# A change to a kernel

A Trainium2 kernel in Tile. Each change is traced through the code before it is run; then its result is given, and at the end why.

## The inputs

The reference program's inputs, by name, type and shape:

~~~text
L0_attn_x: float32 [16, 256, 128]
L0_attn_Wq: float32 [1024, 128]
L0_attn_Wk: float32 [256, 128]
L0_attn_Wv: float32 [256, 128]
L0_attn_Wo: float32 [128, 1024]
L0_attn_qA: float32 [8, 128]
L0_attn_qB: float32 [1024, 8]
L0_attn_kA: float32 [8, 128]
L0_attn_kB: float32 [256, 8]
L0_attn_vA: float32 [8, 128]
L0_attn_vB: float32 [256, 8]
L0_attn_oA: float32 [8, 1024]
L0_attn_oB: float32 [128, 8]
L0_ffn_router_w: float32 [8, 128]
L0_ffn_router_b: float32 [8]
L0_ffn_lang_w: float32 [4, 128]
L0_ffn_lang_b: float32 [4]
L0_ffn_w1: float32 [8, 128, 512]
L0_ffn_b1: float32 [8, 512]
L0_ffn_w2: float32 [8, 512, 128]
L0_ffn_b2: float32 [8, 128]
L1_attn_W_qkv: float32 [128, 384]
L1_attn_b_qkv: float32 [384]
L1_attn_W_out: float32 [128, 128]
L1_attn_b_out: float32 [128]
L1_ffn_gw: float32 [128, 32]
L1_ffn_gb: float32 [32]
L1_ffn_w1: float32 [32, 128, 64]
L1_ffn_b1: float32 [32, 64]
L1_ffn_w3: float32 [32, 128, 64]
L1_ffn_b3: float32 [32, 64]
L1_ffn_w2: float32 [32, 64, 128]
L1_ffn_b2: float32 [32, 128]
L1_ffn_sw1: float32 [128, 128]
L1_ffn_sb1: float32 [128]
L1_ffn_sw3: float32 [128, 128]
L1_ffn_sb3: float32 [128]
L1_ffn_sw2: float32 [128, 128]
L1_ffn_sb2: float32 [128]
~~~

## The kernel

This version passes the check below. Parts that the changes do not touch are left out, as marked.

~~~python
import math
from contextlib import ExitStack
import concourse.bass as bass
import concourse.tile as tile
from concourse import mybir
from concourse.ap import dram_disjoint_views
from concourse._compat import with_exitstack
F32 = mybir.dt.float32
F32R = mybir.dt.float32r
BF16 = mybir.dt.bfloat16
I32 = mybir.dt.int32
U32 = mybir.dt.uint32
AF = mybir.ActivationFunctionType
ALU = mybir.AluOpType
AX = mybir.AxisListType
PSUM = bass.MemoryType.PSUM
SP = mybir.EngineType.SP
P = 128
NB = 16
NT = 32
T = NT * P
D = 128
EPS = 1e-5
HQ, HKV, HD = 16, 4, 64
# ... lines 25 to 29 left out
GROUPS = ((0, 14), (14, 16))
WD = 2 * P + D + 2
def bc(ap, shape):
    return ap.to_broadcast(shape)
LAT = {"PE": 0.2, "ACT": 0.13, "DVE": 0.13, "POOL": 0.08, "SP": 2.3}
STICK = 8.0
TO = {"PE": 0.15, "POOL": 0.1, "SP": 0.6}
class View:
    def __init__(self, buf, chain, shape, dtype, region):
        self.buf, self.chain, self.shape = buf, chain, tuple(shape)
        self.dtype, self.region = dtype, region
    def _then(self, step, shape, dtype=None, region=None):
        return View(self.buf, self.chain + (step,), shape, dtype or self.dtype,
                    region or self.region)
    def __getitem__(self, idx):
        idx = idx if isinstance(idx, tuple) else (idx,)
        shape, axis, spans = [], 0, []
        for i in idx:
            if i is None:
                shape.append(1)
                continue
            n = self.shape[axis]
            if isinstance(i, int):
                spans.append((i, i + 1))
            else:
                lo, hi, st = i.indices(n)
                spans.append((lo, hi))
                shape.append((hi - lo + st - 1) // st)
            axis += 1
        shape += self.shape[axis:]
# ... lines 60 to 64 left out
    def rearrange(self, pat, **kw):
        left, right = (s.strip() for s in pat.split("->"))
        size, axis, tok = dict(kw), 0, left.replace("(", " ( ").replace(")", " ) ").split()
        k = 0
        while k < len(tok):
            n = self.shape[axis]
            if tok[k] == "(":
                e = tok.index(")", k)
                names = tok[k + 1:e]
                free = [m for m in names if m not in size]
                for m in names:
                    if m in size:
                        n //= size[m]
                for m in free:
                    size[m] = n
                k = e
            else:
                size[tok[k]] = n
            k += 1
            axis += 1
        shape, grp = [], None
        for m in right.replace("(", " ( ").replace(")", " ) ").split():
            if m == "(":
                grp = 1
            elif m == ")":
                shape.append(grp)
                grp = None
            elif grp is None:
                shape.append(size[m])
            else:
                grp *= size[m]
        return self._then(lambda a: a.rearrange(pat, **kw), shape)
    def bitcast(self, dt):
        return self._then(lambda a: a.bitcast(dt), self.shape, dt)
    def to_broadcast(self, shape):
        return self._then(lambda a: a.to_broadcast(shape), shape)
    def get(self):
        a = self.buf.get()
        for f in self.chain:
            a = f(a)
        return a
    def free(self):
        n = 1
        for s in self.shape[1:]:
            n *= s
        return n
class Buf:
    def __init__(self, tag, cap, psum, shape, dtype):
        self.tag, self.cap, self.psum, self.shape, self.dtype = tag, cap, psum, shape, dtype
        self.slot = None
        self.real, self.first, self.users = None, None, []
        self.acc = {"r": [], "w": [], "c": []}
        self.view = View(self, (), shape, dtype, tuple((0, n) for n in (tuple(shape) + (1,))[:2]))
# ... lines 118 to 135 left out
def _overlap(a, b):
    return all(x[0] < y[1] and y[0] < x[1] for x, y in zip(a, b))
class Program:
    def __init__(self):
        self.ops, self.t, self.bufs, self.gate = [], 0.0, [], None
    def at(self, t):
        self.t = t
    def buf(self, shape, dtype, tag=None, cap=1, psum=False):
        b = Buf(tag, cap, psum, shape, dtype)
        if not psum:
            self.bufs.append(b)
        return b.view
    def token(self, tag=None, cap=1):
        return Buf(tag, cap, False, (1, 1), None).view
    def add(self, eng, dur, fn, reads=(), writes=(), shared=(), lat=None):
        op = Op()
        op.eng, op.dur, op.fn = eng, dur, fn
# ... lines 153 to 156 left out
        if self.gate is not None:
            op.preds[self.gate] = -1
        for kind, views in (("r", reads), ("w", writes), ("c", shared)):
            for v in views:
                b = v.buf
                hits = {"r": "wc", "w": "rwc", "c": "rw"}[kind]
                for h in hits:
                    for reg, o in b.acc[h]:
                        if o is not op and _overlap(reg, v.region):
                            raw = kind == "r" or h == "c"
                            op.preds[o] = max(op.preds.get(o, 0), 1 if raw else 0)
        for kind, views in (("r", reads), ("w", writes), ("c", shared)):
            for v in views:
                b = v.buf
                if kind == "w":
                    for h in "rwc":
                        b.acc[h] = [z for z in b.acc[h]
                                    if not (z[0][0][0] >= v.region[0][0]
                                            and z[0][0][1] <= v.region[0][1]
                                            and z[0][1][0] >= v.region[1][0]
                                            and z[0][1][1] <= v.region[1][1])]
                b.acc[kind].append((v.region, op))
                if not b.users or b.users[-1] is not op:
                    b.users.append(op)
                if b.tag is not None:
                    if b.first is None:
                        b.first = op
                        op.allocs.append(b)
                    elif b.first is not op:
                        op.preds.setdefault(b.first, -1)
        for o, raw in op.preds.items():
            o.succs.append((op, raw))
        op.left = len(op.preds)
        op.ready = 0.0
        self.ops.append(op)
        return op
    @staticmethod
    def wait(o, eng, raw):
        if raw < 0:
            return 0.0
        if o.eng == eng:
            if eng == "SP":
                return o.lat
            return o.lat if raw and eng != "PE" else 0.0
        return o.lat + TO.get(eng, 0.0)
    def order(self):
        avail, free, slots, queue = {}, {}, {}, {}
        for op in sorted(self.ops, key=lambda o: (o.prio, o.idx)):
            for b in op.allocs:
                if not b.psum:
                    queue.setdefault(b.tag, []).append(b)
        for q in queue.values():
            q.reverse()
        for op in self.ops:
            avail.setdefault(op.eng, [])
            free[op.eng] = 0.0
            if op.left == 0:
                avail[op.eng].append(op)
        freed = {}
        banks = {k: None for k in range(8)}
        def released(b, eng):
            if b is None:
                return 0.0
            if id(b) in freed:
                return freed[id(b)]
            t = 0.0
            for u in b.users:
                if u.start is None:
                    return None
                t = max(t, u.end + self.wait(u, eng, 0))
            freed[id(b)] = t
            return t
# ... lines 229 to 232 left out
        while len(done) < n:
            best = None
            for e, ops in avail.items():
                lo, cand = None, []
                for op in ops:
# ... lines 238 to 261 left out
                    if op.tbl not in (None, table):
                        t += max(1.3, STICK - (t - since))
                    cand.append((t, op))
                    if lo is None or t < lo:
                        lo = t
# ... lines 267 to 288 left out
            for b in op.allocs:
                if b.psum:
                    banks[b.slot] = b
                else:
                    slots[b.tag].append(b)
                    queue[b.tag].pop()
            for s, raw in op.succs:
                s.ready = max(s.ready, op.end + self.wait(op, s.eng, raw))
                s.left -= 1
                if s.left == 0:
                    avail[s.eng].append(s)
            done.append(op)
        return sorted(done, key=lambda o: (o.start, o.idx))
    def place(self):
        cells = []
        bufs = [b for b in self.bufs if b.users]
        for b in bufs:
            b.t0 = min(u.start for u in b.users)
            b.t1 = max(u.end + u.lat for u in b.users) + 0.5
            b.n = 1
            for s in b.shape[1:]:
                b.n *= s
            b.n = -(-b.n // 8) * 8
        for b in sorted(bufs, key=lambda b: (-b.n, b.t0)):
            kind = b.dtype if b.dtype in (BF16, F32R) else F32
            fit = [c for c in cells if c[1] == kind
                   and all(o.t1 <= b.t0 or b.t1 <= o.t0 for o in c[2])]
            cell = min(fit, key=lambda c: (c[0], min(abs(o.t1 - b.t0) for o in c[2])), default=None)
            if cell is None:
                cell = [b.n, kind, []]
                cells.append(cell)
            cell[2].append(b)
        return cells
    def run(self, sbp, banks):
        order = self.order()
        for op in order:
            for b in op.allocs:
                if b.psum:
                    b.slot = banks[b.slot]
        for k, (n, kind, bufs) in enumerate(self.place()):
            t = sbp.tile([P, n], kind, name=f"cell{k}", tag=f"cell{k}")
            for b in bufs:
                b.slot = t
        for op in order:
            op.fn()
def _views(x, acc):
    if isinstance(x, View):
        acc.append(x)
def _val(x):
    return x.get() if isinstance(x, View) else x
class Engine:
    def __init__(self, prog, name, real):
        self.prog, self.name, self.real = prog, name, real
    def __getattr__(self, fn):
        def call(*args, **kw):
            outs, ins = [], []
            k0 = 0
            also = kw.pop("also", ())
            if "out" in kw:
                _views(kw["out"], outs)
            elif args:
                _views(args[0], outs)
                k0 = 1
            if "accum_out" in kw:
                _views(kw["accum_out"], outs)
            for x in args[k0:]:
                _views(x, ins)
            for k, x in kw.items():
                if k not in ("out", "accum_out"):
                    _views(x, ins)
            dur = cost(self.name, fn, args, kw, outs, ins)
            real = getattr(self.real, fn)
            op = self.prog.add(
                self.name, dur,
                lambda: real(*[_val(x) for x in args], **{k: _val(x) for k, x in kw.items()}),
                ins, outs, also)
            if fn == "activation":
                op.tbl = args[2]
            return op
        return call
def cost(eng, fn, args, kw, outs, ins):
# ... lines 370 to 383 left out
    if eng == "ACT":
        t = 0.051 + n / 1200 + (0.0 if psum else 0.042)
        return t + 0.094 * isinstance(kw.get("bias"), View) + 0.093 * ("accum_out" in kw)
    if eng == "DVE":
        if fn == "reciprocal":
# ... lines 389 to 401 left out
def mk_kernel(ctx, tc, a, out, stop=None):
    nc = tc.nc
    pg = Program()
    V, A, G, PE, S = (Engine(pg, n, e) for n, e in (
        ("DVE", nc.vector), ("ACT", nc.scalar), ("POOL", nc.gpsimd), ("PE", nc.tensor),
        ("SP", nc.sync)))
    sbp = ctx.enter_context(tc.tile_pool(name="sb", bufs=1))
    psp = ctx.enter_context(tc.tile_pool(name="ps", bufs=1, space=PSUM))
    TL0 = 0
    PBUFS = {"s": (0, 1, 2), "t": (3,), "m": (4, 5), "av": (6, 7),
             "s1": (0, 1, 2, 3), "e1": (0, 1, 2, 3), "m1": (4, 5), "av1": (6, 7)}
    banks = [psp.tile([P, 512], F32, name=f"bank{k}", tag=f"bank{k}") for k in range(8)]
    O0 = {"ln": -18, "kv": -17, "ktr": -14, "q0": -15, "q1": -9, "qtr0": -7.5, "qtr1": 0, "dq": 1,
          "s": -4, "mx": -0.5, "ex": 2.5, "t": 0, "cp": -1, "av": 2, "rd": 0, "nrm": -5, "out": 6, "rt": 2}
    O1 = {"ga": -18, "ln": -21, "qkv": -26, "st": -17, "m": -12, "q2": 4, "e": 6, "av": 14, "o": 33,
          "rt": 34}
    CPV = (0, 2, 4, 5, 6, 8, 10, 12, 14, 15)
    def sb(shape, name, bufs=3, dt=F32):
        return pg.buf(shape, dt, name, bufs)
    def keep(shape, name, dt=F32):
        return pg.buf(shape, dt)
    def bank(tag, shape):
        v = pg.buf([P, 512], F32, tag, PBUFS[tag], True)
        k = 1
        for s in shape:
            k *= s
        v = v[:, :k]
        if len(shape) == 2:
            v = v.rearrange("p (a b) -> p a b", a=shape[0])
        elif len(shape) == 3:
            v = v.rearrange("p (a b c) -> p a b c", a=shape[0], b=shape[1])
        return v
    def dma(dst, src, reads=(), writes=(), shared=()):
        outs, ins = [], []
        _views(dst, outs)
        _views(src, ins)
        n = (outs or ins)[0]
        byt = 4 * n.free() * n.shape[0]
        return pg.add("SP", 0.46, lambda: nc.sync.dma_start(_val(dst), _val(src)),
                      ins + list(reads), outs + list(writes), shared, 2.3 + byt / 3.6e5)
    def load(name, shape, src, dt=F32):
        t = keep(shape, name, dt)
        dma(t, src)
        return t
    ident = load("ident", [P, P], a["c_ident"])
    x_sb = keep([P, NT, D], "x_sb")
    xin = a["x"].rearrange("(t p) d -> p t d", p=P)
    dma(x_sb[:, 0:2, :], xin[:, 0:2, :])
    def lt(name, shape, src):
        t = sb(shape, name, 1)
        dma(t, src)
        return t
    wq = lt("wq", [P, 1024], a["wqT"])
# ... lines 455 to 460 left out
    vb = lt("vb", [8, 256], a["vBT"])
    cq = load("cq", [P, 2, HD], a["c_cq"])
    sq = load("sq", [P, 2, HD], a["c_sq"])
    ck = load("ck", [P, 2, HD], a["c_ck"])
    sk = load("sk", [P, 2, HD], a["c_sk"])
    ob = lt("ob", [8, P], a["oBT"])
    oa = lt("oa", [8, 1024], a["oA"])
    wo = load("wo", [P, 8, D], a["woT"])
    for c in range(1, 16):
        dma(x_sb[:, 2 * c : 2 * c + 2, :], xin[:, 2 * c : 2 * c + 2, :])
    upf = lt("upf", [P, P], a["c_upper"])
    iota = load("iota", [P, 40], a["c_iota"])
# ... lines 473 to 479 left out
    V.memset(zero, 0.0)
    def layer_norm(src, n, tag, bufs=2):
        st = sb([P, n, 6], "st" + tag)
        mv = sb([P, n, 2], "mv" + tag)
        rs = sb([P, n], "rs" + tag)
        h = sb([P, n, D], tag, bufs)
        for i in range(n):
            V.bn_stats(st[:, i, :], src[:, i, :])
        for i in range(n):
            V.bn_aggr(mv[:, i, :], st[:, i, :])
        G.tensor_scalar(rs, mv[:, :, 1], EPS, None, ALU.add)
        G.tensor_tensor(rs, rs, half[:, 0:n], ALU.pow)
        for i in range(n):
            V.tensor_scalar(h[:, i, :], src[:, i, :], mv[:, i, 0:1], rs[:, i : i + 1],
                            ALU.subtract, ALU.mult)
        return h
    def transposed(h, n, tag, also=()):
        pt = bank(tag, [n, P])
        for i in range(n):
            PE.transpose(pt[:, i, :], h[:, i, :], ident, also=also)
        return pt
    def split_T(h, tag, bk="m"):
        hi = sb([P, 2, P], tag + "h", 2, F32R)
        lo = sb([P, 2, P], tag + "l", 2, F32R)
        pt = transposed(h, 2, bk, [hi, lo])
        A.copy(hi, pt)
        V.tensor_tensor(lo, pt, hi.bitcast(F32), ALU.subtract)
        return hi, lo
    def split_w(w, shape, name):
        hi, lo = keep(shape, name + "h", F32R), keep(shape, name + "l", F32R)
        A.copy(hi, w)
        V.tensor_tensor(lo, w, hi.bitcast(F32), ALU.subtract)
        return hi, lo
    def route_common(gr, ix, tabs, t0, n, h, bk):
# ... lines 514 to 527 left out
            lhs = [ones] * i + [upper] * (i < n)
            for m, w in enumerate(lhs):
                PE.matmul(rk[:, i, :], w, mk[:, m, :], start=(m == 0), stop=(m == len(lhs) - 1))
        pf = sb([P, n, Ek], "pf" + sfx, 2)
        V.tensor_tensor(pf, rk[:, 0:n, :], bc(carry[:, None, :], [P, n, Ek]), ALU.add)
        V.tensor_tensor(carry, rk[:, n, :], carry, ALU.add)
        V.tensor_tensor(oh, oh, bc(pf[:, :, None, :], [P, n, Kk, Ek]), ALU.mult)
        pr = posf_all[:, t0 : t0 + n, :]
        V.tensor_reduce(pr, oh, AX.X, ALU.add)
        V.tensor_copy(pos_all[:, t0 : t0 + n, :], pr)
        def scatter(m, i, k):
            off, src = pos_all[:, t0 + i, k : k + 1], h[:, i, :]
            pg.add("POOL", 1.04, lambda: nc.gpsimd.indirect_dma_start(
                out=gr.xv[m], out_offset=bass.IndirectOffsetOnAxis(ap=off.get(), axis=0),
                in_=src.get(), in_offset=None), [src, off], [], [gr.xt], 2.5)
        for i in range(n):
            for k in range(Kk):
                scatter((t0 + i - gr.t0) * Kk + k, i, k)
    class Group:
        def __init__(self, n, lay, b0, b1, Ek, Kk, SLk):
            self.b0, self.b1, self.t0, self.t1 = b0, b1, 2 * b0, 2 * b1
            tok = 256 * (b1 - b0)
            self.E, self.K, self.SL, self.R = Ek, Kk, SLk, tok + SLk
            self.S = tok * Kk // SLk + Ek - 1
            self.sfx = f"{lay}"
            rows = (Ek + 1) * self.R
            self.xb = nc.dram_tensor(f"xb{lay}{n}", [rows, D], F32, kind="Internal").ap()
            self.yb = nc.dram_tensor(f"yb{lay}{n}", [self.S * SLk, D], F32, kind="Internal").ap()
            self.nx = (self.t1 - self.t0) * Kk
            self.xv = dram_disjoint_views(self.xb, self.nx + 1)
            self.xt, self.yt = pg.token(), pg.token()
            self.base, self.carry = keep([P, Ek], "base"), keep([P, Ek], "carry")
            for t in (self.base, self.carry):
                V.tensor_scalar(t, iota[:, 0:Ek], float(self.R), float(SLk), ALU.mult, ALU.add)
            pad = self.xv[self.nx].rearrange("(e r) d -> e r d", e=Ek + 1)[:, 0:SLk, :]
            dma(pad.rearrange("e (p i) d -> p e (i d)", p=P),
                bc(zero[:, None, : SLk // P * D], [P, Ek + 1, SLk // P * D]), shared=[self.xt])
    G0 = [Group(n, 0, b0, b1, E0, K0, SL0) for n, (b0, b1) in enumerate(GROUPS)]
    pos0 = keep([P, NT, K0], "pos0", I32)
    posf0 = keep([P, NT, K0], "posf0")
    ixf0 = keep([P, NT, K0], "ixf0")
    tabs0 = (pos0, posf0, ixf0)
    wgt0 = keep([P, NT, K0], "wgt0")
    rw = load("rw", [P, 12], a["rw"])
    rb = load("rb", [P, 12], a["rb"])
    rdd = [nc.dram_tensor(f"rdd{i}", [4, 256], F32, kind="Internal").ap() for i in range(8)]
    rdt = [pg.token() for i in range(8)]
    for c in range(2):
        lp = bank("m", [512])
        PE.matmul(lp, qa, qb[:, c * 512 : (c + 1) * 512], start=True, stop=True)
        sl = wq[:, c * 512 : (c + 1) * 512]
        V.scalar_tensor_tensor(sl, lp, 2.0, sl, ALU.mult, ALU.add)
    lp = bank("m", [512])
    PE.matmul(lp[:, 0:256], ka, kb, start=True, stop=True)
    PE.matmul(lp[:, 256:512], va_, vb, start=True, stop=True)
    V.scalar_tensor_tensor(wkv, lp, 2.0, wkv, ALU.mult, ALU.add)
    wkvh, wkvl = split_w(wkv, [P, 512], "wkv")
    wqh, wql = split_w(wq, [P, 1024], "wq")
    for c in range(2):
        lp = bank("m", [4, P])
        for j in range(4):
            jj = 4 * c + j
            PE.matmul(lp[:, j, :], oa[:, jj * P : (jj + 1) * P], ob, start=True, stop=True)
        wc = wo[:, 4 * c : 4 * c + 4, :]
        V.scalar_tensor_tensor(wc, lp, 2.0, wc, ALU.mult, ALU.add)
    def rope(src, nh, ct, st, i, key):
        t1 = sb([P, nh, HD], "t1" + key, 2)
        t2 = sb([P, nh, HD], "t2" + key, 2)
        V.tensor_tensor(t1, src, bc(ct[:, i, None, :], [P, nh, HD]), ALU.mult)
        V.tensor_tensor(t2[:, :, 0:32], src[:, :, 32:64],
                        bc(st[:, i, None, 0:32], [P, nh, 32]), ALU.mult)
        V.tensor_tensor(t2[:, :, 32:64], src[:, :, 0:32],
                        bc(st[:, i, None, 32:64], [P, nh, 32]), ALU.mult)
        return t1, t2
    def proj(hi, lo, i, wh, wl, c0, n):
        pq = bank("m", [n])
        cs = slice(c0, c0 + n)
        PE.matmul(pq, hi[:, i, :], wh[:, cs], start=True, stop=False)
        PE.matmul(pq, lo[:, i, :], wh[:, cs], start=False, stop=False)
        PE.matmul(pq, hi[:, i, :], wl[:, cs], start=False, stop=True)
        return pq
    def l0_qkv(b):
        def step(name, k=0.0):
            pg.at(TL0 + HQ * b + O0[name] + k)
        xb = x_sb[:, 2 * b : 2 * b + 2, :]
        step("ln")
        h = layer_norm(xb, 2, "h")
        hi, lo = split_T(h, "hT")
        vt = sb([P, 2, 256], "VT", 2)
        KH = sb([P, HKV, 256], "KH", 2, F32R)
        KL = sb([P, HKV, 256], "KL", 2, F32R)
        T1 = [sb([P, 8, 256], "T1", 4, F32R) for _ in range(2)]
        ks = {}
        for i in range(2):
            step("kv", i)
            pk = proj(hi, lo, i, wkvh, wkvl, 0, 512)
            A.copy(vt[:, i, :], pk[:, 256:512])
            t1, t2 = rope(pk[:, 0:256].rearrange("p (h d) -> p h d", h=HKV), HKV, ck, sk, i, "k")
            G.tensor_tensor(t1, t1, t2, ALU.add)
            kb_ = bc(t1[:, :, None, :], [P, HKV, 2, HD])
            kh = sb([P, HKV, 2, HD], "kh", 2)
            kl = sb([P, HKV, 2, HD], "kl", 2)
            A.copy(kh.bitcast(F32R), kb_)
            G.tensor_tensor(kl, kb_, kh, ALU.subtract)
            ks[0, i], ks[1, i] = kh, kl
        for w, dst in ((0, KH), (1, KL)):
            for c in range(2):
                step("ktr", 2 * w + c)
                pt = bank("m", [2, 2, P])
                for hh in range(2):
                    for i in range(2):
                        PE.transpose(pt[:, hh, i, :], ks[w, i][:, 2 * c + hh, :, :]
                                     .rearrange("p a b -> p (a b)"), ident)
                A.copy(dst[:, 2 * c : 2 * c + 2, :], pt.rearrange("p a b c -> p a (b c)"))
        for c in range(2):
            qs = []
            for i in range(2):
                step(f"q{c}", i)
                pq = proj(hi, lo, i, wqh, wql, c * 512, 512)
                t1, t2 = rope(pq.rearrange("p (h d) -> p h d", h=8), 8, cq, sq, i, "q")
                q = sb([P, 8, 2, HD], f"qs{i}", 2)
                G.tensor_tensor(q[:, :, 0, :].bitcast(F32R), t1, t2, ALU.add)
                G.tensor_tensor(t1, t1, q[:, :, 0, :], ALU.subtract)
                G.tensor_tensor(q[:, :, 1, :], t1, t2, ALU.add)
                qs.append(q)
            for d in range(4):
                step(f"qtr{c}", d * O0["dq"])
                pt = bank("m", [2, 2, P])
                for hh in range(2):
                    for i in range(2):
                        PE.transpose(pt[:, hh, i, :], qs[i][:, 2 * d + hh, :, :]
                                     .rearrange("p a b -> p (a b)"), ident)
                A.copy(T1[c][:, 2 * d : 2 * d + 2, :], pt.rearrange("p a b c -> p a (b c)"))
        return T1, KH, KL, vt
    def l0_heads(b, T1, KH, KL, vt):
        ao = sb([P, 8, 256], "ao", 2)
        for g in range(HKV):
            av = bank("av", [2, 256])
            den = sb([P, 2, 4], "den")
            for j in range(2):
                pts = []
                for e in range(2):
                    h = 4 * g + 2 * j + e
                    pg.at(TL0 + HQ * b + h + O0["s"])
                    sp = bank("s", [2, 256])
                    for i in range(2):
                        lh = T1[h // 8][:, h % 8, i * P : (i + 1) * P]
                        PE.matmul(sp[:, i, :], lh, KH[:, g, :], start=True, stop=False)
                        PE.matmul(sp[:, i, :], lh, KL[:, g, :], start=False, stop=True)
                    nm = sb([P, 2], "nm", 4)
                    pg.at(TL0 + HQ * b + h + O0["mx"])
                    V.tensor_reduce(nm, sp, AX.X, ALU.max, negate=True)
                    pr = sb([P, 2, 256], "pr", 3)
                    pg.at(TL0 + HQ * b + h + O0["ex"])
                    for i in range(2):
                        A.activation(pr[:, i, :], sp[:, i, :], AF.Exp, bias=nm[:, i : i + 1],
                                     accum_out=den[:, i, h % 4 : h % 4 + 1])
                    tp = bank("t", [2, 256])
                    pg.at(TL0 + HQ * b + h + O0["t"])
                    for kt in range(2):
                        for i in range(2):
                            PE.transpose(tp[:, kt, i * P : (i + 1) * P],
                                         pr[:, i, kt * P : (kt + 1) * P], ident)
                    pt = sb([P, 2, 256], "pt", 4)
                    pg.at(TL0 + HQ * b + h + O0["cp"])
                    if h % 16 in CPV:
                        V.tensor_copy(pt, tp)
                    else:
                        A.copy(pt, tp)
                    pts.append(pt)
                pg.at(TL0 + HQ * b + h + O0["av"])
                for kt in range(2):
                    for e in range(2):
                        PE.matmul(av[64 * e : 64 * e + 64, j, :], vt[:, kt, g * HD : (g + 1) * HD],
                                  pts[e][:, kt, :], start=(kt == 0), stop=(kt == 1))
            rd = sb([P, 2, 4], "rd")
            pg.at(TL0 + HQ * b + 4 * g + 3 + O0["rd"])
            V.reciprocal(rd, den)
            rt = bank("m", [256])
            for i in range(2):
                PE.transpose(rt[0:4, i * P : (i + 1) * P], rd[:, i, :], ident)
            r4 = sb([4, 256], "r4")
            A.copy(r4, rt[0:4, :])
            n = (b * HKV + g) % 8
            dv = rdd[n]
            dma(dv, r4, writes=[rdt[n]])
            bcn = sb([P, 2, 256], "bcn", 3)
            for s in range(2):
                dma(bcn[64 * s : 64 * s + 64, :, :],
                    bass.AP(dv.tensor, dv.offset + s * 256, [[0, 64], [512, 2], [1, 256]]),
                    reads=[rdt[n]])
            pg.at(TL0 + HQ * b + 4 * g + 3 + O0["nrm"])
            V.tensor_tensor(ao[:, 2 * g : 2 * g + 2, :], av, bcn, ALU.mult)
        xb = x_sb[:, 2 * b : 2 * b + 2, :]
        pg.at(TL0 + HQ * b + 15 + O0["out"])
        po = bank("m", [2, D])
        for i in range(2):
            for j in range(7, -1, -1):
                PE.matmul(po[:, i, :], ao[:, j, i * P : (i + 1) * P], wo[:, j, :],
                          start=(j == 7), stop=(j == 0))
        V.tensor_tensor(xb, po, xb, ALU.add)
    def route0(gr, t0, n):
        h = layer_norm(x_sb[:, t0 : t0 + n, :], n, "h2", 2)
        pt = transposed(h, n, "m")
        hT = sb([P, n, P], "h2T", 2)
        A.copy(hT, pt)
        lg = bank("m", [n, 12])
        for i in range(n):
            PE.matmul(lg[:, i, :], hT[:, i, :], rw, start=True, stop=True)
        L = sb([P, n, 12], "L")
        V.tensor_tensor(L, lg, bc(rb[:, None, :], [P, n, 12]), ALU.add)
        m4 = sb([P, n], "m4")
        V.tensor_reduce(m4, L[:, :, 8:12], AX.X, ALU.max, negate=True)
        e4 = sb([P, n, 4], "e4")
        V.tensor_tensor(e4, L[:, :, 8:12], bc(m4[:, :, None], [P, n, 4]), ALU.add)
        A.activation(e4, e4, AF.Exp)
        s4 = sb([P, n], "s4")
        V.tensor_reduce(s4, e4, AX.X, ALU.add)
        V.reciprocal(s4, s4)
        lp5 = sb([P, n, 5], "lp5")
        V.memset(lp5[:, :, 4:5], 0.0)
        V.tensor_tensor(lp5[:, :, 0:4], e4, bc(s4[:, :, None], [P, n, 4]), ALU.mult)
        ew = sb([P, n, 4], "ew")
        V.tensor_tensor(ew, lp5[:, :, 0:4], lp5[:, :, 1:5], ALU.add)
        L2 = sb([P, n, 8], "L2")
        for q in range(2):
            V.scalar_tensor_tensor(L2[:, :, 4 * q : 4 * q + 4], ew, 0.1,
                                   L[:, :, 4 * q : 4 * q + 4], ALU.mult, ALU.add)
        m8 = sb([P, n], "m8")
        V.tensor_reduce(m8, L2, AX.X, ALU.max, negate=True)
        e8 = sb([P, n, 8], "e8")
# ... lines 759 to 775 left out
    ORDER = [("L0", 0), ("M0", 0), ("L1", 0), ("M0", 1), ("L1", 1), ("M1", 0), ("D1", 1)]
    def l0():
        q = l0_qkv(0)
        n = 0
        for b in range(NB):
# ... lines 781 to 783 left out
            if b == G0[n].b1:
                n += 1
            pg.at(TL0 + HQ * b + 15 + O0["rt"])
            if b % 2 == 1:
                route0(G0[n], 2 * b - 2, 4)
# ... lines 789 to 793 left out
    if stop == "a0":
        dma(out.rearrange("(t p) d -> p t d", p=P), x_sb)
        with nc.allow_low_precision("x"), tc.manual_schedule():
            pg.run(sbp, banks)
        return
    def slot_table(gr):
# ... lines 800 to 803 left out
        cnt = sb([P, Ek], "cnt" + sfx, 1)
        V.tensor_tensor(cnt, carry, basev, ALU.subtract)
        V.tensor_scalar(cnt, cnt, float(SLk - 1), None, ALU.add)
        ci = sb([P, Ek], "ci" + sfx, 1, I32)
# ... lines 808 to 815 left out
        st = sb([P, Ek], "sta" + sfx, 1)
        V.tensor_tensor(st, cum, nt, ALU.subtract)
        dl = sb([P, Ek], "dl" + sfx, 1)
        V.scalar_tensor_tensor(dl, cum, float(SLk), carry, ALU.mult, ALU.subtract)
        tab = sb([P, ng, 2], "tab" + sfx, 1)
        cmp = sb([P, ng, Ek], "cmp" + sfx, 1)
# ... lines 822 to 838 left out
        V.tensor_scalar(ev, ev, float(Ek * Rk), None, ALU.add)
        V.tensor_tensor(tab[:, :, 0], ev, bv, ALU.subtract)
        tp = bank("m", [ng, 128])
        for g in range(ng):
            PE.transpose(tp[0:2, g, :], tab[:, g, :], ident)
        ti = sb([2, ng * P], "ti" + sfx, 1, I32)
        V.tensor_copy(ti, tp[0:2].rearrange("p a b -> p (a b)"))
        t1 = sb([1, ng * P], "tr" + sfx, 1, I32)
        dma(t1, ti[1:2, :])
        return (ti, t1), dl
    def y_positions(gr, tabs, dl):
        Ek, Kk, t0, t1, sfx = gr.E, gr.K, gr.t0, gr.t1, gr.sfx
        pos_all, posf_all, ixf_all = tabs
        for c in range(t0, t1, 256 // Ek // Kk):
            ce = min(t1, c + 256 // Ek // Kk)
            CH = (ce - c) * Kk
            sl = lambda t: t[:, c:ce, :].rearrange("p t k -> p (t k)")
# ... lines 856 to 862 left out
    def slot_regs(rows, s, n, lim):
        tok, box = pg.token("regs", 2), {}
        def read():
            box["v"] = [nc.values_load_multi_w_load_instructions(
                t.get()[0:1, s : s + n], engines=[SP], min_val=0, max_val=lim[r],
                skip_runtime_bounds_check_because="slot tables are bounded by construction")[1]
                for r, t in enumerate(rows)]
        pg.add("SP", 0.1 * n, read, list(rows), [tok], lat=0.1)
        return tok, box
    def gather(dst, src, off, ytok):
        pg.add("POOL", 1.04, lambda: nc.gpsimd.indirect_dma_start(
            out=dst.get(), out_offset=None, in_=src,
            in_offset=bass.IndirectOffsetOnAxis(ap=off.get(), axis=0)), [off, ytok], [dst],
            lat=2.5)
    GRP = 8
    def slot0(gr, s, tok, box):
# ... lines 879 to 889 left out
        w1l = sb([P, F0], "w1l", 2, F32R)
        A.copy(w1h, wt[:, 0:F0])
        V.tensor_tensor(w1l, wt[:, 0:F0], w1h.bitcast(F32), ALU.subtract)
        hi, lo = split_T(xg, "xT")
        hT = sb([P, 4, 256], "hTT", 2)
        for c in range(2):
            pu = bank("s", [2, 256])
            for m in range(2):
                cs = slice((2 * c + m) * P, (2 * c + m + 1) * P)
                PE.matmul(pu[:, m, :], w1h[:, cs], hi, start=True, stop=False)
                PE.matmul(pu[:, m, :], w1h[:, cs], lo, start=False, stop=False)
# ... lines 901 to 905 left out
        py = bank("av", [2, D])
# ... lines 907 to 911 left out
        V.tensor_tensor(yg, py, bc(wt[:, None, 2 * F0 + 4 : W0], [P, 2, D]), ALU.add)
        dma(gr.yb[s * SL0 : (s + 1) * SL0, :].rearrange("(p i) d -> p i d", p=P), yg,
            shared=[gr.yt])
    def moe0(gr):
        pg.at(gr.tm)
        rows, dl = slot_table(gr)
        for s in range(gr.S):
            if s % GRP == 0:
                pg.at(gr.tm + 1.5 * s)
                tok, box = slot_regs(rows, s, min(GRP, gr.S - s), (E0 * gr.R, E0 - 1))
            slot0(gr, s, tok, box)
        pg.at(gr.tm + 3)
        y_positions(gr, tabs0, dl)
# ... lines 925 to 939 left out
    bql = sb([1, 384], "bql", 1, F32R)
    A.copy(bqh, bq)
    V.tensor_tensor(bql, bq, bqh.bitcast(F32), ALU.subtract)
    on1 = keep([1, P], "on1", F32R)
    V.memset(on1.bitcast(F32), 1.0)
# ... lines 945 to 948 left out
    NBUF = 3
    QS, KS, VS = [], [], []
    for n in range(NBUF):
        for lst, nm_ in ((QS, "QS"), (KS, "KS"), (VS, "VS")):
            t = keep([P, 2, H1, 32], f"{nm_}{n}")
            G.memset(t, 0.0)
            lst.append(t)
        G.memset(KS[n][:, :, :, 0:1], 1.0)
        G.memset(KS[n][:, :, :, 25:26], 1.0)
        G.memset(VS[n][:, :, :, 8:9], math.sqrt(D))
    def stackT(src, dst):
        dst = dst if isinstance(dst, list) else [dst, dst]
        for c in range(2):
            pt = bank("m1", [2, 2, P])
            for gg in range(2):
                g = 2 * c + gg
                for i in range(2):
                    PE.transpose(pt[:, gg, i, :], src[:, i, 4 * g : 4 * g + 4, :]
                                 .rearrange("p a b -> p (a b)"), ident, also=[dst[c]])
            yield c, pt
    def stack_q(src, tag):
        dst = sb([P, 4, 256], tag, 2, F32R)
        for c, pt in stackT(src, dst):
            A.copy(dst[:, 2 * c : 2 * c + 2, :], pt.rearrange("p a b c -> p a (b c)"))
        return dst
    KD, NKD = [], 2
    for n in range(NKD):
        KD.append([keep([P, 2, 4, 256], "KD", F32R) for _ in range(2)])
        for t in KD[n]:
            for g in range(2):
                G.memset(t[:, g].bitcast(F32), 0.0)
    def stack_k(src, dst):
        for c, pt in stackT(src, dst):
            for j in range(4):
                rs = slice(32 * j, 32 * j + 32)
                A.copy(dst[c][rs, :, j, :], pt[rs].rearrange("p a b c -> p a (b c)"))
    def l1_pre(B1, g0, b):
        xb = x_sb[:, 2 * b : 2 * b + 2, :]
        qs, ks, vs = QS[b % NBUF], KS[b % NBUF], VS[b % NBUF]
        for i in range(2):
            for k in range(K0):
# ... lines 990 to 997 left out
        for i in range(2):
            pq = bank("m1", [384])
            PE.matmul(pq, hi[:, i, :], wqkh, start=True, stop=False, also=[qs, ks, vs])
            PE.matmul(pq, lo[:, i, :], wqkh, start=False, stop=False)
            PE.matmul(pq, hi[:, i, :], wqkl, start=False, stop=False)
# ... lines 1003 to 1006 left out
            for o in (1, 17):
                A.copy(qs[:, i, :, o : o + 8].bitcast(F32R), q)
            V.tensor_tensor(qs[:, i, :, 9:17], q, qs[:, i, :, 1:9], ALU.subtract)
            for o in (1, 9):
                A.copy(ks[:, i, :, o : o + 8].bitcast(F32R), k)
            V.tensor_tensor(ks[:, i, :, 17:25], k, ks[:, i, :, 1:9], ALU.subtract)
            A.copy(vs[:, i, :, 0:8], v)
        pg.at(B1 + 16 * (b - g0.b0) + O1["st"])
        kd = KD[b % NKD]
        stack_k(ks, kd)
        return kd, stack_q(qs, "qT")
    def l1_heads(B1, b, kd, qT):
        xb = x_sb[:, 2 * b : 2 * b + 2, :]
        qs, vs = QS[b % NBUF], VS[b % NBUF]
        nm = sb([P, 2, H1], "nm1", 2)
        for g in range(4):
# ... lines 1023 to 1031 left out
        pg.at(B1 + 16 * b + O1["q2"])
        V.tensor_copy(qs[:, :, :, 0].bitcast(F32R), nm)
        V.tensor_tensor(qs[:, :, :, 25], nm, qs[:, :, :, 0], ALU.subtract)
        qT2 = stack_q(qs, "qT2")
        if b + NBUF < NB:
            V.memset(qs[:, :, :, 0:1], 0.0)
            V.memset(qs[:, :, :, 25:26], 0.0)
        avs = sb([P, 4, 256], "avs", 2)
        for g in range(4):
# ... lines 1041 to 1043 left out
            for j in range(4):
# ... lines 1045 to 1050 left out
                A.activation(pt, sp, AF.Exp)
                pts.append(pt)
            pg.at(B1 + 16 * b + O1["av"] + 4 * g + 3)
            for kt in range(2):
# ... lines 1055 to 1057 left out
            if g % 2 == 1:
                A.copy(avs[:, g - 1 : g + 1, :], av)
        pg.at(B1 + 16 * b + O1["o"])
        o = sb([P, 2, H1, D1], "o1", 2)
        for i in range(2):
            pt = bank("m1", [H1, 32])
            for g in range(4):
                PE.transpose(pt[:, 4 * g : 4 * g + 4, :].rearrange("p a b -> p (a b)"),
                             avs[:, g, i * P : (i + 1) * P], ident)
            rd = sb([P, H1], "rd1")
            V.reciprocal(rd, pt[:, :, 8])
            V.tensor_tensor(o[:, i], pt[:, :, 0:8], bc(rd[:, :, None], [P, H1, D1]), ALU.mult)
        pt = bank("m1", [2, P])
        for i in range(2):
            PE.transpose(pt[:, i, :], o[:, i].rearrange("p a b -> p (a b)"), ident)
        oT = sb([P, 2, P], "oT", 2)
        A.copy(oT, pt)
        xo = sb([P, 2, D], "xo", 2)
        G.tensor_tensor(xo, xb, bc(bout[:, None, :], [P, 2, D]), ALU.add)
# ... lines 1077 to 1080 left out
    def route1(gr, t0, n):
        h = layer_norm(x_sb[:, t0 : t0 + n, :], n, "h4", 2)
        pt = transposed(h, n, "m1")
        hT = h4T[t0 // n]
        A.copy(hT, pt)
        lg = bank("m1", [n, E1])
        for i in range(n):
            PE.matmul(lg[:, i, :], hT[:, i, :], gw, start=True, stop=True)
        L = sb([P, n, E1], "L1")
        V.tensor_tensor(L, lg, bc(gb[:, None, :], [P, n, E1]), ALU.add)
        m = sb([P, n], "mm1")
        V.tensor_reduce(m, L, AX.X, ALU.max, negate=True)
# ... lines 1093 to 1115 left out
        V.tensor_tensor(gk, bc(iota[:, None, 0:8, None], [P, n, 8, 4]),
                        bc(gf[:, :, None, :], [P, n, 8, 4]), ALU.is_equal)
        kp = sb([P, n, 8], "kp1")
        V.tensor_reduce(kp, gk, AX.X, ALU.add)
        V.tensor_scalar(kp, kp, 2.0, -1.0, ALU.mult, ALU.add)
        ms = sb([P, n, E1], "ms1", 2)
        V.tensor_tensor(ms.rearrange("p i (g c) -> p (i g) c", c=4), s4,
                        bc(kp.rearrange("p i g -> p (i g)")[:, :, None], [P, n * 8, 4]), ALU.min)
        v8 = sb([P, n, 8], "v81")
        ix = sb([P, n, 8], "ix1", 3, U32)
# ... lines 1126 to 1140 left out
    NH = 4
    HH = []
    for n in range(NH):
        t = keep([65, 256], f"HH{n}")
        V.memset(t, 1.0)
        HH.append(t)
    sw1 = load("sw1", [P, P], a["sw1"])
    sw3 = load("sw3", [P, P], a["sw3"])
# ... lines 1149 to 1168 left out
    def shared(tm, c):
        pg.at(tm)
        gt = shared_hidden(c)
        xb = x_sb[:, 4 * c : 4 * c + 4, :]
        po = bank("m", [4, D])
        for i in range(4):
            PE.matmul(po[:, i, :], gt[:, i, :], sw2, start=True, stop=True)
        V.tensor_tensor(xb, po, xb, ALU.add)
    cwd = nc.dram_tensor("cwd", [E1, (NT - TD0) * P], F32, kind="Internal").ap()
    cwt = pg.token()
    def dense1(tm, step):
        n4 = (NT - TD0) // 4
        pg.at(tm)
        po, hidden, cts = [], [], []
        for c in range(n4):
            pt = bank("m", [4, P])
            for i in range(4):
                PE.transpose(pt[0:E1, i, :], cw[:, 4 * c + i, :], ident)
            ct = sb([E1, 4, P], f"ct{c}", 1)
            A.copy(ct, pt[0:E1])
            dma(cwd[:, c * 512 : (c + 1) * 512], ct.rearrange("p a b -> p (a b)"), shared=[cwt])
            cts.append(ct)
        for c in range(n4):
            gt = shared_hidden(TD0 // 4 + c)
            pc = bank("t", [512])
            po.append(pc)
            PE.matmul(pc, sw2, gt.rearrange("p a b -> p (a b)"), start=True, stop=False)
            PE.matmul(pc, b2d, cts[c].rearrange("p a b -> p (a b)"), start=False, stop=False)
        for q in range(E1 // 2):
            pg.at(tm + step * (q + 1))
            wt = sb([P, WD], "wd", 3)
            dma(wt, a["recd"][q])
            for c in range(n4):
                wb = sb([P, 512], "wb", 3)
                for s in range(2):
                    dma(wb[64 * s : 64 * s + 64, :],
                        bass.AP(cwd.tensor, cwd.offset + (2 * q + s) * n4 * 512 + c * 512,
                                [[0, 64], [1, 512]]), reads=[cwt])
# ... lines 1207 to 1216 left out
        for c in range(n4):
            t = TD0 + 4 * c
            yt = sb([P, 512], "sd", 2)
            A.copy(yt, po[c])
            pt = bank("m", [4, D])
            for i in range(4):
                PE.transpose(pt[:, i, :], yt[:, i * P : (i + 1) * P], ident)
            V.tensor_tensor(x_sb[:, t : t + 4, :], pt, x_sb[:, t : t + 4, :], ALU.add)
            dma(out.rearrange("(t p) d -> p t d", p=P)[:, t : t + 4, :], x_sb[:, t : t + 4, :])
    def slot1(gr, s, tok, box):
        j = s % GRP
# ... lines 1228 to 1237 left out
        xT = sb([P, 256], "xT1", 2)
        A.copy(xT, px.rearrange("p a b -> p (a b)"))
        pu = bank("s", [256])
        PE.matmul(pu, wt[:, 0:P], xT, start=True, stop=True)
        sl = sb([P, 256], "sl", 2)
        A.activation(sl[64:128, :], pu[0:64, :], AF.Silu, bias=wt[0:64, 256:257])
        hh = HH[s % NH]
        V.scalar_tensor_tensor(hh[0:64, :], pu[64:128, :], wt[64:128, 256:257],
                               sl[64:128, :], ALU.add, ALU.mult)
        py = bank("av", [2, D])
        for i in range(2):
            PE.matmul(py[:, i, :], hh[:, i * P : (i + 1) * P], wt[0:65, P : 2 * P],
                      start=True, stop=True)
        if s % 4 == 0:
# ... lines 1252 to 1280 left out
    def l1(B1, g0, g1):
        pg.at(B1 + O1["ga"])
        q = l1_pre(B1, g0, g0.b0)
        for b in range(g0.b0, g0.b1):
            if b + 1 < g0.b1:
                pg.at(B1 + 16 * (b + 1 - g0.b0) + O1["ga"])
                qn = l1_pre(B1, g0, b + 1)
            l1_heads(B1 - 16 * g0.b0, b, *q)
            pg.at(B1 + 16 * (b - g0.b0) + O1["rt"])
            if b % 2 == 1:
                route1(g1, 2 * b - 2, 4)
            q = qn
# ... lines 1293 to 1374 left out
def kernel(**inputs):
# ... lines 1376 to 1381 left out
    for n, v in d.items():
        arrays[f"in_{n}_dram"] = v
        aps[n] = nc.dram_tensor(f"in_{n}_dram", v.shape, mybir.dt.from_np(v.dtype),
                                kind="ExternalInput").ap()
    out = nc.dram_tensor("out_0_dram", (T, D), F32, kind="ExternalOutput").ap()
# ... lines 1387 to 1391 left out
~~~

## The check

Each version is built for the chip and then run in the instruction-level simulator with its race detector on. The run must end, and the outputs must be finite and agree with the reference within bounds. A version can fail by a data race, a semaphore race, a deadlock, NaN or inf, wrong values, a read of memory that it has not written, or a refusal by the build. The simulator fills memory that was never written with NaN and refuses most reads of bytes that still belong to an earlier tile. Tile gives a tile its slot at its first write; tiles of one tag take their slots in the order in which the code first writes them, while other ready work may be reordered; a deadlock over slots is found when the kernel is built.

## Change 1, to the kernel above

~~~diff
--- before.py
+++ after.py
@@ -570,7 +570,7 @@
     wgt0 = keep([P, NT, K0], "wgt0")
     rw = load("rw", [P, 12], a["rw"])
     rb = load("rb", [P, 12], a["rb"])
-    rdd = [nc.dram_tensor(f"rdd{i}", [4, 256], F32, kind="Internal").ap() for i in range(8)]
+    rdd = [nc.dram_tensor(f"rdd{i}", [8, P], F32, kind="Internal").ap() for i in range(8)]
     rdt = [pg.token() for i in range(8)]
     for c in range(2):
         lp = bank("m", [512])
@@ -617,53 +617,62 @@
         KH = sb([P, HKV, 256], "KH", 2, F32R)
         KL = sb([P, HKV, 256], "KL", 2, F32R)
         T1 = [sb([P, 8, 256], "T1", 4, F32R) for _ in range(2)]
-        ks = {}
+        ks = []
         for i in range(2):
             step("kv", i)
             pk = proj(hi, lo, i, wkvh, wkvl, 0, 512)
             A.copy(vt[:, i, :], pk[:, 256:512])
             t1, t2 = rope(pk[:, 0:256].rearrange("p (h d) -> p h d", h=HKV), HKV, ck, sk, i, "k")
-            G.tensor_tensor(t1, t1, t2, ALU.add)
-            kb_ = bc(t1[:, :, None, :], [P, HKV, 2, HD])
-            kh = sb([P, HKV, 2, HD], "kh", 2)
-            kl = sb([P, HKV, 2, HD], "kl", 2)
-            A.copy(kh.bitcast(F32R), kb_)
-            G.tensor_tensor(kl, kb_, kh, ALU.subtract)
-            ks[0, i], ks[1, i] = kh, kl
-        for w, dst in ((0, KH), (1, KL)):
-            for c in range(2):
-                step("ktr", 2 * w + c)
-                pt = bank("m", [2, 2, P])
-                for hh in range(2):
-                    for i in range(2):
-                        PE.transpose(pt[:, hh, i, :], ks[w, i][:, 2 * c + hh, :, :]
-                                     .rearrange("p a b -> p (a b)"), ident)
-                A.copy(dst[:, 2 * c : 2 * c + 2, :], pt.rearrange("p a b c -> p a (b c)"))
+            k = sb([P, HKV, HD], "ks", 4)
+            G.tensor_tensor(k, t1, t2, ALU.add)
+            ks.append(k)
+        step("ktr")
+        kp = bank("m", [2, 2, P])
+        for c in range(2):
+            for i in range(2):
+                PE.transpose(kp[:, c, i, :], ks[i][:, 2 * c : 2 * c + 2, :]
+                             .rearrange("p a b -> p (a b)"), ident, also=[KH])
+        kp = kp.rearrange("p a b c -> p a (b c)")
+        kf = sb([P, 2, 256], "kf", 2)
+        V.tensor_copy(kf, kp)
+        for s in range(2):
+            src = slice(64 * s, 64 * s + 64)
+            for r in range(2):
+                dst = slice(64 * r, 64 * r + 64)
+                A.copy(KH[dst, s::2, :], kp[src])
+                G.tensor_tensor(KL[dst, s::2, :], kf[src], KH[src, s::2, :].bitcast(F32),
+                                ALU.subtract)
         for c in range(2):
             qs = []
             for i in range(2):
                 step(f"q{c}", i)
                 pq = proj(hi, lo, i, wqh, wql, c * 512, 512)
                 t1, t2 = rope(pq.rearrange("p (h d) -> p h d", h=8), 8, cq, sq, i, "q")
-                q = sb([P, 8, 2, HD], f"qs{i}", 2)
-                G.tensor_tensor(q[:, :, 0, :].bitcast(F32R), t1, t2, ALU.add)
-                G.tensor_tensor(t1, t1, q[:, :, 0, :], ALU.subtract)
-                G.tensor_tensor(q[:, :, 1, :], t1, t2, ALU.add)
+                q = sb([P, 8, HD], "qs", 4)
+                G.tensor_tensor(q, t1, t2, ALU.add)
                 qs.append(q)
-            for d in range(4):
+            for d in range(2):
                 step(f"qtr{c}", d * O0["dq"])
                 pt = bank("m", [2, 2, P])
                 for hh in range(2):
                     for i in range(2):
-                        PE.transpose(pt[:, hh, i, :], qs[i][:, 2 * d + hh, :, :]
-                                     .rearrange("p a b -> p (a b)"), ident)
-                A.copy(T1[c][:, 2 * d : 2 * d + 2, :], pt.rearrange("p a b c -> p a (b c)"))
+                        PE.transpose(pt[:, hh, i, :], qs[i][:, 4 * d + 2 * hh : 4 * d + 2 * hh + 2, :]
+                                     .rearrange("p a b -> p (a b)"), ident, also=[T1[c]])
+                pt = pt.rearrange("p a b c -> p a (b c)")
+                qf = sb([P, 2, 256], "qf", 2)
+                V.tensor_copy(qf, pt)
+                for s in range(2):
+                    src, dst = slice(64 * s, 64 * s + 64), slice(64 - 64 * s, 128 - 64 * s)
+                    hs = slice(4 * d + s, 4 * d + 4, 2)
+                    A.copy(T1[c][src, hs, :], pt[src])
+                    G.tensor_tensor(T1[c][dst, hs, :], qf[src], T1[c][src, hs, :].bitcast(F32),
+                                    ALU.subtract)
         return T1, KH, KL, vt
     def l0_heads(b, T1, KH, KL, vt):
         ao = sb([P, 8, 256], "ao", 2)
         for g in range(HKV):
             av = bank("av", [2, 256])
-            den = sb([P, 2, 4], "den")
+            den = sb([P, 4, 2], "den")
             for j in range(2):
                 pts = []
                 for e in range(2):
@@ -681,7 +690,7 @@
                     pg.at(TL0 + HQ * b + h + O0["ex"])
                     for i in range(2):
                         A.activation(pr[:, i, :], sp[:, i, :], AF.Exp, bias=nm[:, i : i + 1],
-                                     accum_out=den[:, i, h % 4 : h % 4 + 1])
+                                     accum_out=den[:, h % 4, i : i + 1])
                     tp = bank("t", [2, 256])
                     pg.at(TL0 + HQ * b + h + O0["t"])
                     for kt in range(2):
@@ -700,17 +709,16 @@
                     for e in range(2):
                         PE.matmul(av[64 * e : 64 * e + 64, j, :], vt[:, kt, g * HD : (g + 1) * HD],
                                   pts[e][:, kt, :], start=(kt == 0), stop=(kt == 1))
-            rd = sb([P, 2, 4], "rd")
+            rd = sb([P, 4, 2], "rd")
             pg.at(TL0 + HQ * b + 4 * g + 3 + O0["rd"])
             V.reciprocal(rd, den)
-            rt = bank("m", [256])
-            for i in range(2):
-                PE.transpose(rt[0:4, i * P : (i + 1) * P], rd[:, i, :], ident)
-            r4 = sb([4, 256], "r4")
-            A.copy(r4, rt[0:4, :])
+            rt = bank("m", [P])
+            PE.transpose(rt[0:8, :], rd.rearrange("p a b -> p (a b)"), ident)
+            r8 = sb([8, P], "r8")
+            A.copy(r8, rt[0:8, :])
             n = (b * HKV + g) % 8
             dv = rdd[n]
-            dma(dv, r4, writes=[rdt[n]])
+            dma(dv, r8, writes=[rdt[n]])
             bcn = sb([P, 2, 256], "bcn", 3)
             for s in range(2):
                 dma(bcn[64 * s : 64 * s + 64, :, :],
~~~

### Trace

1. The diff in order.
   - `rdd`: the eight DRAM scratch tensors change from [4, 256] to [8, P], 1024 elements either way.
   - K part: `ks` becomes a list of tiles [P, 4, 64], tag "ks", cap 4. The tags "kh" and "kl" disappear.
   - K transposes: four "m" banks of work become one, `kp` [2, 2, P], 512 fp32. New tile `kf` [P, 2, 256], cap 2. A loop over `s` and `r` fills `KH` and `KL` by 64-partition halves.
   - Q part: `q` becomes [P, 8, 64], tag "qs", cap 4. Two banks per `c` replace four. New tile `qf`, cap 2. `T1[c]` is filled by halves.
   - `den` and `rd` become [P, 4, 2], and the accumulator column is `den[:, h % 4, i : i + 1]`.
   - `rt` is one transpose of eight columns, `r8` is [8, P], and the DMA writes `r8` to `rdd[n]`.

2. The `rdd` layout. Does the reader still find the right head? `rd.rearrange("p a b -> p (a b)")` puts head `a`, token half `b` in column 2a+b. The transpose puts it in row 2a+b of `rt[0:8, :]`, and DRAM row 2a+b starts at (2a+b)·128 = 256a + 128b. The former tensor held head a, token 128b+q at 256a + 128b + q, the same offset. The reader uses offset `s * 256` with steps [512, 2] and [1, 256]: for s=1, j=1 it starts at 768, head 3. The values match, and `writes=[rdt[n]]` with `reads=[rdt[n]]` is unchanged.

3. `den` bytes. Heads 4g to 4g+3 give `h % 4` = 0..3 and i = 0, 1, so all eight columns are written before `V.reciprocal(rd, den)`. Each accumulator output is one column, and the reciprocal reads the whole view. `rt[0:8, :]` is 8 partitions × 128 columns, all written by the single transpose and all read by `A.copy(r8, rt[0:8, :])`.

4. K transposes. `ks[i][:, 2 * c : 2 * c + 2, :]` flattens to 128 columns: head 2c in 0..63 and head 2c+1 in 64..127. So `kp[0:64, c, :]` holds head 2c and `kp[64:128, c, :]` holds head 2c+1. The bank is 2·2·128 = 512 fp32, exactly 2 KiB. `KH[dst, s::2, :]` selects heads s and s+2, that is, c = 0 and 1. In `View.__getitem__`, s=0 gives (4-0+1)//2 = 2 and s=1 gives (4-1+1)//2 = 2, both equal to the two entries of `kp[src]`. Shapes agree.

5. Who writes the KH bytes that the subtraction reads? Two lines of the inner body:
   `A.copy(KH[dst, s::2, :], kp[src])`
   `G.tensor_tensor(KL[dst, s::2, :], kf[src], KH[src, s::2, :].bitcast(F32), ALU.subtract)`
   The copy writes partitions `dst`; the subtraction reads partitions `src`.
   - s=0, r=0: src 0:64, dst 0:64. The copy writes KH[0:64, heads 0,2], which the subtraction reads. Good.
   - s=0, r=1: dst 64:128. The copy writes KH[64:128, heads 0,2]; the subtraction reads KH[0:64, heads 0,2], written one trip before. Good.
   - s=1, r=0: src 64:128, dst 0:64. The copy writes KH[0:64, heads 1,3]; the subtraction reads KH[64:128, heads 1,3]. The writes so far are [0:64; 0,2], [64:128; 0,2] and [0:64; 1,3]. None covers the bytes read.
   - s=1, r=1: the copy writes KH[64:128, heads 1,3], after the read.

6. Could `order()` put the s=1, r=1 copy first? `add` records the earlier read in `acc["r"]`, and a later write hits "rwc" with overlapping regions, so the copy gets the subtraction as a predecessor. The order is read first, then write. The conservative second span of the s=0, r=1 write, if kept as (0, 4), only adds a predecessor to the read; it supplies no bytes for heads 1 and 3. The `also=[KH]` on the transposes marks a shared access and writes nothing to KH.

7. Do those bytes hold something at block 0? `place()` lets buffers of one kind share a cell when their lifetimes are apart. KH has 1024 elements of F32R. Anything sharing its cell must also be F32R, and since placement goes from large to small, a candidate printed as written before it would be T1 or KD (2048) or `wqh`, `wql` (1024). `wqh` and `wql` are still read by the projections of all blocks. The first T1 tiles are used with KH in the scores, and those of block 1 are produced at step 1 or later, while KH of block 0 lives to head 15. A KD or later tile in the cell would come after KH. No printed earlier tile leaves data there, although the cells built by omitted code cannot be listed in full. In block 0 the read therefore meets bytes never written, and the result would be NaN in KL[0:64, heads 1,3]. In later blocks it would be stale KH data of another tile.

8. Q path, same test. `A.copy(T1[c][src, hs, :], pt[src])` writes the `src` half, and the subtraction reads `T1[c][src, hs, :]` and writes the other half. For s=1, d=1: src 64:128, dst 0:64, heads 5 and 7; the read bytes are written one line before. For odd heads the high part lies in 64:128 and the low part in 0:64; since KH and KL are meant to be duplicated in both halves, the contraction over 128 partitions is unaffected. All eight heads of `T1[c]` get both halves.

9. Operand legality. GpSimd reads only `kf`, `qf`, KH and T1, all SBUF; PSUM is copied out by VectorE first, as the PSUM page of the Trainium skill requires. Both inputs of each subtraction start on the same partition. The output may start 64 partitions away; the Trainium skill describes each core working on its own 16 partitions for `tensor_tensor` and does not say whether a shifted output is refused. This stays an open risk of a refusal.

10. `kp` and `pt` are each read by ScalarE and VectorE, with no recorded read-read edge in `Program`. Two different engines on one bank and quadrant collide, reads included, by the PSUM page of the Trainium skill. Tile serializes same-bank pairs of two engines within a tensor, which orders them, so nothing arises here.

11. Weighing. The s=1, r=0 subtraction reads KH partitions 64:128, heads 1 and 3, one trip before their only writer, and the recorded dependencies fix that order on every schedule. It occurs in block 0 before any score is formed. Had the run gone on, NaN in KL or wrong scores would follow, but the read of unwritten memory comes first. The shifted GpSimd output is only a possible refusal. The forecast is a failure by the unwritten read.

Verdict before the run: it reads memory that it has not written, or goes out of bounds (chance of passing: 4 in 100).

### Result

The version read memory that it had not written, or went out of bounds.

~~~text
RuntimeError: Attempt to read data for sbuf tensor cell11_82 (id: 17) accessed memory that's uninitialized
~~~

## Trying a fix

Step 5 found this fault: the uninitialized bytes of `cell11_82` (id 17) are likely those of `KH[64:128]`, heads 1 and 3, read at s=1, r=0. A repair can make the copy with `dst` equal to `src` come first; the Q path already has that order.

~~~diff
--- before.py
+++ after.py
@@ -638,5 +638,5 @@
         for s in range(2):
             src = slice(64 * s, 64 * s + 64)
-            for r in range(2):
+            for r in (s, 1 - s):
                 dst = slice(64 * r, 64 * r + 64)
                 A.copy(KH[dst, s::2, :], kp[src])
~~~

For s=1 the trips become r=1, r=0, so the copy fills `KH[64:128]`, heads 1 and 3, before either subtraction reads them; s=0 keeps its order. Tile counts and space stay as in the change. What remains is a fault hidden so far, perhaps in the GpSimd outputs 64 partitions away from their inputs. The values and layouts agree, so a pass is likelier. Chance of passing: 77 in 100.

The patched version passed the check.

The pass confirms the order of copy and subtraction, and it showed no fault from the shifted GpSimd outputs that the forecast feared; the patched version was not run on a chip. The patch cures the fault: the same copies and subtractions run, with only the two trips at s=1 exchanged. It gives up no part of the change.

## Why change 1 failed

The rule that decides the case, that a read needs an earlier write of the same bytes, comes from the stated check. Before the change, `A.copy(kh.bitcast(F32R), kb_)` filled all of `kh` before `kl` was formed, so no half could be missing. A chip would be harmed too (not run): by the code, `KL[0:64]` for heads 1 and 3 would be computed from leftover bytes.

The trace in hindsight. Step 5 decided it, by listing the writes before the s=1, r=0 read; step 6 fixed the order. Both recount correctly.

Step 7 is false where it says "a candidate printed as written before it would be T1 or KD (2048) or `wqh`, `wql` (1024)". `place()` may put a smaller F32R buffer into a cell that a larger one opened, so `wkvh` and `wkvl` (512 elements) and the `hTh` and `hTl` of block 0 (256), all written before `KH`, are candidates too. The first two are still read by the projections of later blocks, and the run met unwritten bytes, so the conclusion stands. The step's "stale KH data of another tile" for later blocks is not shown, since another F32R buffer may have used the cell last. The step also leaned on omitted code, as it admitted. Step 9 is too narrow where it says that GpSimd reads only `kf`, `qf`, KH and T1: `G.tensor_tensor(k, t1, t2, ALU.add)` and its counterpart for `q` read `t1` and `t2`, which are SBUF tiles as well.

The patched version keeps the shifted GpSimd outputs, so its pass settles, for this build, the refusal doubted in step 9.

To carry over. When a tile is filled in parts and a step reads a part back before all are filled, list for every such read which parts have been written and which is read, above all in a loop where the source part changes but the order of the destinations does not.
